# A change to a kernel

A Trainium2 kernel in raw Bass. Each change is traced through the code before it is run; then its result is given, and at the end why.

## The inputs

From the reference program:

~~~python
kernel_name = 'mk_perceiver_d1_seqx_r8_c4ef7a'
~~~

The reference program's inputs, by name, type and shape:

~~~text
x: float32 [32, 64, 128]
ctx_1024: float32 [32, 128, 128]
mask_SxS2_ik0: int32 [64, 128]
L0_xattn_Wq: float32 [128, 128]
L0_xattn_bq: float32 [128]
L0_xattn_Wk: float32 [128, 128]
L0_xattn_bk: float32 [128]
L0_xattn_Wv: float32 [128, 128]
L0_xattn_bv: float32 [128]
L0_xattn_Wo: float32 [128, 128]
L0_xattn_bo: float32 [128]
L0_attn_A: float32 [32]
L0_attn_Wb: float32 [128, 32]
L0_attn_bb: float32 [32]
L0_attn_Wc: float32 [32, 128]
L0_attn_bc: float32 [128]
L0_attn_Wd: float32 [128, 128]
L0_attn_bd: float32 [128]
L0_attn_Wdelta: float32 [128, 32]
L0_attn_bdelta: float32 [32]
L0_ffn_routers: float32 [4, 128, 16]
L0_ffn_W1: float32 [16, 128, 512]
L0_ffn_W2: float32 [16, 512, 128]
~~~

## The kernel

This version passes the check below. Parts that the changes do not touch are left out, as marked.

~~~python
from contextlib import ExitStack
import concourse.bass as bass
from concourse import mybir
P = 128
F32 = mybir.dt.float32
BF16 = mybir.dt.bfloat16
I32 = mybir.dt.int32
ACT = mybir.ActivationFunctionType
ALU = mybir.AluOpType
AX = mybir.AxisListType.X
EPS = 1e-5
MASKED = -1e30
# ... lines 13 to 15 left out
def perceiver_block(nc, x, ctx, mask, Wq, bq, Wk, bk, Wv, bv, Wo, bo, A, Wb, bb, Wc, bc, Wd, bd,
                    Wdelta, bdelta, routers, W1, W2, out):
    B, S, D = x.shape
    T = ctx.shape[1]
    HD = D // HEADS
    H = A.shape[0]
    L, _, E = routers.shape
    FF = W1.shape[2]
    N = B * S
    NT = N // P
# ... lines 26 to 29 left out
    PIECES = NT + E - 1
    PC = 32
    FC = FF // P
    FIRST = 4
    ADDED = NT - 6
    PARTS = [(0, 4), (4, 7), (7, 10), (10, 13), (13, 16)]
    HALVES = [(0, 8), (8, 16)]
    assert D == P and T == P and S * 2 == P and NG == 4 and E == 16 and L % 2 == 0
    x_t = x.rearrange("b s d -> (b s) d").rearrange("(t p) d -> p t d", p=P)
    ctx_t = ctx.rearrange("b t d -> t b d")
    ROW = 132
    LG = E
    WW = LG + D
    OLD, GATE, ID = D, D + 1, D + 2
# ... lines 44 to 49 left out
    with ExitStack() as stack:
# ... lines 51 to 55 left out
        wq, wk, wv, wo, wd = (sb(n, [P, D]) for n in ("wq", "wk", "wv", "wo", "wd"))
        wdl, wb = sb("wdl", [D, H]), sb("wb", [D, H])
        wc_own = sb("wc_own", [P, NG, D])
# ... lines 59 to 61 left out
        rt = sb("rt", [P, L, E])
        bqc, bkc = sb("bqc", [P, 1]), sb("bkc", [P, 1])
        bvr, bor, bcr, bdr = (sb(n, [P, D]) for n in ("bvr", "bor", "bcr", "bdr"))
# ... lines 65 to 86 left out
        xs = sb("xs", [P, NT, D])
        cur = sb("cur", [P, NT, D])
# ... lines 89 to 94 left out
        xln = sb("xln", [P, 2, D])
        cx = sb("cx", [P, 2, BT, D])
# ... lines 97 to 100 left out
        bvr2 = sb("bvr2", [P, BT * D])
# ... lines 102 to 109 left out
        ex, eq, nth, rk = (sb(n, [P, 256]) for n in ("ex", "eq", "nth", "rk"))
        ohb = sb("ohb", [P, 256], BF16)
        nmx, mx, sm, place, hop, counts, ends, shift = (
            sb(n, [P, 16]) for n in ("nmx", "mx", "sm", "place", "hop", "counts", "ends", "shift"))
        place_i, source_i, token_i = (sb(n, [P, NT], I32) for n in ("place_i", "source_i", "token_i"))
        expert_at, piece_at = (sb(n, [P, NT]) for n in ("expert_at", "piece_at"))
        xin = sb("xin", [P, NT, ROW])
        sums = [sb(f"sums{i}", [P, NT, LG + ROW]) for i in range(2)]
        yrows = [rows[:, :, LG:LG + ROW] for rows in sums]
        zero_rows = sb("zero_rows", [P, 4 * ROW])
        starts, token = sb("starts", [P, E]), sb("token", [P, NT])
        row_i, tile_i = sb("row_i", [P, NT], I32), sb("tile_i", [P, NT], I32)
        vals = sb("vals", [P, NT, 2], BF16)
        oht = sb("oht", [P, NT, NT], BF16)
        carried = sb("carried", [P, NT, 2, NT], BF16)
        ohr = sb("ohr", [P, NT, P], BF16)
        wpiece = sb("wpiece", [P, PC])
        end_i = sb("end_i", [1, E], I32)
        first_piece = sb("first_piece", [1, E])
        pcmp = sb("pcmp", [1, PC, E - 1])
        pexp, pexp_tile = sb("pexp", [1, PC]), sb("pexp_tile", [1, PC])
        piece_expert = sb("piece_expert", [1, PC], I32)
        piece_tile = sb("piece_tile", [1, PC], I32)
        xT = vm[:].rearrange("p u n x -> p (u n x)")[:, 0:N]
        th, hh, w1_piece = pp[:, 0:2, :], pp[:, 2:4, :], ppT[:, 0:2, :]
        w2_routed = cur[:].rearrange("p t d -> p (t d)").rearrange("p (n l e) -> p n l e", l=L - 2, e=E)
        ends_cmp = curT[:, 0:NT * E].rearrange("p (k e) -> p k e", e=E)
        jump = curT[:, NT * E:2 * NT * E].rearrange("p (k e) -> p k e", e=E)
        piece_hot = curT[:, 2 * NT * E:4 * NT * E].rearrange("p (j k) -> p j k", k=NT)
        w2T = [pp[:, u, :] if u < 4 else ppT[:, u - 2, :] for u in (0, 1, 2, 3, 4, 5, 0, 1, 2, 3, 4, 5, 0, 1, 4, 5)]
        flip_bank = [banks[b] for b in (6, 7, 6, 7, 5, 6, 0, 1, 2, 3, 7, 0, 5, 6, 7, 4)]
        names = """x_first_loaded x_loaded w_loaded later_loaded w1_loaded w2_loaded stored rows_stored
            consts_pool consts_late consts_dve consts_mm dve_step act_step
            stats_ready sqrt_ready offset_ready ln_even ln_odd
            xln_ready tr_done a_evac qk_done v_done qk_evac v_evac qm_ready exp_done
# ... lines 145 to 151 stand in the diff
        s = dict(zip(names, [sem(n) for n in names]))
        ctx_loaded = [sem(f"ctx_loaded{u}") for u in range(2)]
        scored = [sem(f"scored{r}") for r in range(4)]
        x2_gathered = [sem(f"x2_gathered{t}") for t in range(NT)]
        gathered = [sem(f"gathered{t}") for t in range(NT)]
        rowsT_evac = [sem(f"rowsT_evac{q}") for q in range(4)]
        attention_weights = [
            (wk[:], Wk), (wv[:], Wv), (wq[:], Wq), (mask_i[0:S, :], mask), (mask_i[S:P, :], mask), (bqc[:], col(bq)), (bkc[:], col(bk)),
            (bvr[:], bv.partition_broadcast(P)), (wo[:], Wo), (bor[:], bo.partition_broadcast(P))]
        later_weights = [
            (wdl[:], Wdelta), (wb[:], Wb), (wd[:], Wd), (rt[:], routers.rearrange("l d e -> d l e")),
            (bcr[:], bc.partition_broadcast(P)), (bdr[:], bd.partition_broadcast(P))]
        later_weights += [(dst[g * H:(g + 1) * H, :], src) for g in range(NG)
                          for dst, src in ((wc_own[:, g, :], Wc), (bdl4, col(bdelta)), (bb4, col(bb)),
                                           (a4, col(A)))]
        W_ATT = 16 * len(attention_weights)
        W_LATER = 16 * len(later_weights)
        assert len(later_weights) <= 3 * (NT - 4)
        def each_tile(body):
            for t in range(NT):
                body(t, t % 2, first=t == 0, last=t == NT - 1)
        def parts(r):
            return HALVES if r == 0 else PARTS
        def nth_part(r, b):
            return b + 1 + (0 if r == 0 else len(HALVES) + (r - 1) * len(PARTS))
        def nth_placed(r, b):
            return b + 1 + (r - 1) * len(PARTS)
        def rank_bank(b):
            return banks[2] if b == len(PARTS) - 1 else banks[5]
        logits_bank = banks[4], banks[7]
        def experts(a, z):
            return slice(a * E, z * E)
        def ending(tile):
            return [b for b, (a, z) in enumerate(PARTS) if z - 1 == tile]
        def piece_steps(step):
            for i in range(PIECES + 2):
# ... lines 188 to 199 left out
        def _(sp):
# ... lines 201 to 224 left out
            sp.wait_ge(s["zeros_ready"], 1)
# ... lines 226 to 229 left out
            sp.dma_start(out_t, xs[:]).then_inc(s["x2_stored"], 16)
# ... lines 231 to 233 left out
            sp.wait_ge(s["x2_stored"], 16)
        @block.gpsimd
        def _(pool):
# ... lines 237 to 252 left out
            for c in range(2):
                g.tensor_tensor(pair_rows[:, c * S:(c + 1) * S], ident[:, 0:S], ident[:, S:P], ALU.add)
# ... lines 255 to 279 left out
            def queries(t, u):
# ... lines 281 to 284 left out
                for b in range(BT):
                    last = g.tensor_tensor(
                        qm[:, u, b, :, :], qT[:, u, b * S:(b + 1) * S].unsqueeze(1).broadcast_to([P, 4, S]),
                        own_head[:].unsqueeze(2).broadcast_to([P, 4, S]), ALU.mult)
# ... lines 289 to 291 left out
            def xln_tile(t, u):
                if t >= 2:
                    pool.wait_ge(s["tr_done"], t - 1)
                g.tensor_scalar(xln[:, u, :], tile_of(t), mean[:, ds(t, 1)], rstd[:, ds(t, 1)],
                                ALU.subtract, ALU.mult).then_inc(s["xln_ready"], 1)
            def add_out_bias(t):
                pool.wait_ge(s["xln_ready"], t + 1)
                g.tensor_tensor(tile_of(t), tile_of(t), bor[:], ALU.add).then_inc(s["xo_ready"], 1)
# ... lines 300 to 320 left out
            g.memset(zero_rows[:], 0.0).then_inc(s["zeros_ready"], 1)
# ... lines 322 to 325 left out
            g.tensor_tensor(xs[:], xs[:], bcr[:].unsqueeze(1).broadcast_to([P, NT, D]), ALU.add) \
                .then_inc(s["xb_ready"], 1)
            g.memset(sums[1][:, :, 0:LG], 0.0)
            g.memset(yrows[1][:, :, D:ROW], 1.0).then_inc(s["yrow_consts"], 1)
            pool.wait_ge(s["yrow_consts"], 1)
            g.tensor_copy(yrows[1][:, :, ID], sorted_pos[:]).then_inc(s["ids_ready"], 1)
            pool.wait_ge(s["ids_ready"], 1)
            def scatter_rows(r):
                for b, (a, z) in enumerate(parts(r)):
                    pool.wait_ge(s["place_ready"], nth_placed(r, b))
                    for t in range(a, z):
                        g.indirect_dma_start(
                            out=region,
                            out_offset=bass.IndirectOffsetOnAxis(ap=place_i[:, t:t + 1], axis=0),
                            in_=yrows[(r + 1) % 2][:, t, :], in_offset=None).then_inc(s["scattered"], 16)
            def gather_rows(layer):
                for t in range(NT):
                    if t == 0 and layer == 0:
                        pool.wait_ge(s["source_ready"], 1)
                        pool.wait_ge(s["rows_stored"], 16)
                    elif t == 0:
                        pool.wait_ge(s["source_ready"], 2 * layer)
                        pool.wait_ge(s["scattered"], layer * 16 * NT)
                    elif t >= 4:
                        if t == 4 and layer > 0:
                            pool.wait_ge(s["source_ready"], 2 * layer + 1)
                        pool.wait_ge(s["xT_mm"], layer * NT + t - 3)
                    g.indirect_dma_start(
                        out=xin[:, t, :], out_offset=None, in_=token_rows if layer == 0 else region,
                        in_offset=bass.IndirectOffsetOnAxis(ap=source_i[:, t:t + 1], axis=0)) \
                        .then_inc(gathered[t], 16)
            def carry_ids(layer):
                for t in range(NT):
                    pool.wait_ge(gathered[t], (layer + 1) * 16)
                g.tensor_copy(yrows[layer % 2][:, :, OLD:ID + 1:2], xin[:, :, GATE:ID + 1]) \
                    .then_inc(s["ids_ready"], 1)
                g.memset(sums[(layer + 1) % 2][:], 0.0).then_inc(s["y_zeroed"], 1)
                pool.wait_ge(s["ids_ready"], layer + 2)
                pool.wait_ge(s["y_zeroed"], layer + 2)
            def finish_rows():
                for t in range(NT):
                    pool.wait_ge(gathered[t], L * 16)
                g.tensor_copy(token_i[:], xin[:, :, ID]).then_inc(s["token_ready"], 1)
                pool.wait_ge(s["token_ready"], 1)
                pool.wait_ge(s["x2_stored"], 16)
                for t in range(ADDED, NT):
                    pool.wait_ge(s["y_ready"], (L - 1) * PIECES + t)
                    g.indirect_dma_start(
                        out=yrows[0][:, t, 0:D], out_offset=None, in_=out_rows,
# ... lines 375 to 386 stand in the diff
                pool.wait_ge(s["out_scattered"], 16 * NT)
            pool.wait_ge(s["oht_ready"], 1)
            for n in range(2):
                last = g.tensor_tensor(carried[:, :, n, :], oht[:],
                                       vals[:, :, n:n + 1].broadcast_to([P, NT, NT]), ALU.mult)
            last.then_inc(s["carried_ready"], 1)
            for layer in range(L):
                gather_rows(layer)
                if layer + 1 < L:
                    carry_ids(layer)
                    if layer == 0:
                        pool.wait_ge(s["region_cleared"], 16 * E)
                    scatter_rows(layer + 1)
                else:
                    finish_rows()
        @block.scalar
        def _(act):
            a = nc.scalar
            def std_of(n, tiles):
                act.wait_ge(s["stats_ready"], n)
                a.activation(rstd[:, tiles], rstd[:, tiles], ACT.Sqrt).then_inc(s["sqrt_ready"], 1)
            def normalise_odd_quarters(nth, into):
                act.wait_ge(s["offset_ready"], nth + 1)
                for q in (1, 3):
                    for t in range(4 * q, 4 * q + 4):
                        last = a.activation(into[:, t, 0:D], xs[:, t, :], ACT.Identity, bias=offset[:, t:t + 1],
                                            scale=rstd[:, t:t + 1])
                    last.then_inc(s["ln_odd"], 1)
            step = [0]
            std_of(1, slice(0, FIRST))
            act.wait_ge(s["w_loaded"], W_ATT)
            a.mul(bqc[:], bqc[:], float(HD) ** -0.5).then_inc(s["act_step"], 1)
            step[0] += 1
            act.wait_ge(s["act_step"], step[0])
            def evac_qk(t, u):
                act.wait_ge(s["qk_done"], t + 1)
# ... lines 423 to 428 left out
                a.activation(qT[:, u, :], banks[7][:, 0:P], ACT.Identity, bias=bqc[:, 0:1],
                             scale=float(HD) ** -0.5)
                a.activation(kT[:, u, :], banks[7][:, P:3 * P], ACT.Identity, bias=bkc[:, 0:1],
                             scale=1.0).then_inc(s["qk_evac"], 1)
            def exp_scores(t, r, first):
# ... lines 434 to 437 left out
                for k in range(4):
                    last = a.activation(pp[:, r, k * T:(k + 1) * T], banks[r][:, k * T:(k + 1) * T],
                                        ACT.Exp, bias=nmax[:, r, k:k + 1], scale=1.0)
# ... lines 441 to 466 left out
            def evac_fold(e):
                act.wait_ge(s["slot_mm"], e + 1)
                folded = flip_bank[e][:, 0:FC * (L - 1) * E].rearrange("p (c r e) -> p c r e", c=FC, e=E)
                a.copy(w2_blocks[:, e * FC:(e + 1) * FC, 0:LG], folded[:, :, 0, :])
                a.copy(w2_routed[:, e * FC:(e + 1) * FC, :, :], folded[:, :, 1:L - 1, :]).then_inc(s["slot_evac"], 1)
# ... lines 472 to 487 left out
            a.activation(a_tmp[:, 1:2], a_tmp[:, 0:1], ACT.Exp, scale=-1.0)
            act.wait_ge(s["scan_mm"], 1)
            a.activation(sC[:], banks[4][:, :], ACT.Abs, bias=bdl4[:, 0:1]).then_inc(s["scan_abs"], 1)
            act.wait_ge(s["scan_abs"], 1)
            a.activation(sC[:], sC[:], ACT.Exp, scale=-1.0).then_inc(s["act_step"], 1)
            step[0] += 1
            act.wait_ge(s["act_step"], step[0])
            a.activation(sC[:], sC[:], ACT.Ln, bias=1.0)
            a.activation(a_tmp[:, 2:3], a_tmp[:, 1:2], ACT.Ln, bias=1.0).then_inc(s["scan_soft"], 1)
            evac_flip(2)
            evac_flip(3)
            act.wait_ge(s["scan_cum"], 1)
            a.activation(decay[:, :, 1:S + 1], sD[:].rearrange("p (b t) -> p b t", t=S), ACT.Exp,
                         scale=-1.0).then_inc(s["scan_exp"], 1)
            act.wait_ge(s["scan_b"], 1)
            a.activation(sA[:], sD[:], ACT.Exp).then_inc(s["scan_exp"], 1)
            evac_fold(2)
            for q in range(4):
                act.wait_ge(s["scan_out"], q + 1)
                a.copy(xs[:, 4 * q:4 * q + 4, :].rearrange("p t d -> p (t d)"), banks[q][:, :]) \
                    .then_inc(s["x2_ready"], 1)
            a.activation(a_tmp[:, 0:1], keep_any[:], ACT.Sqrt)
            evac_flip(4)
            evac_fold(3)
            std_of(4, slice(0, NT))
            normalise_odd_quarters(1, yrows[1])
            def exponentials(r, b):
                a0, z = parts(r)[b]
                if b < len(PARTS) - 1:
                    act.wait_ge(s["rmax_ready"], nth_part(r, b))
                else:
                    act.wait_ge(s["rmax_early"], r)
                if r == 0:
                    last = a.activation(ex[:, experts(a0, z)], ex[:, experts(a0, z)], ACT.Exp)
                else:
                    for t in range(a0, z):
# ... lines 524 to 530 stand in the diff
                a.copy(curT[:, q * 512:(q + 1) * 512], banks[q][:, :]).then_inc(rowsT_evac[q], 1)
            evac_fold(4)
            evac_flip(5)
            for b in range(2):
                exponentials(0, b)
            for e in range(6, 9):
                evac_flip(e)
            act.wait_ge(s["gates_ready"], 1)
            a.dma_start(token_rows.rearrange("(t p) d -> p t d", p=P), yrows[1]).then_inc(s["rows_stored"], 16)
            evac_fold(5)
            evac_flip(9)
            evac_fold(6)
            evac_flip(10)
            evac_fold(7)
            for e in range(11, E):
                evac_flip(e)
                evac_fold(e - 3)
            def one_layer(layer):
                routes = layer + 1 < L
                act.wait_ge(s["pieces_ready"], layer + 1)
                def step(i):
                    if i < PIECES:
                        e = entry(piece_expert, i, mybir.EngineType.Activation, E - 1)
                        if i >= 2:
                            act.wait_ge(s["h_mm"], layer * PIECES + (i - 1))
                        a.copy(w1_piece[:, i % 2, :], w1[:, ds(e * FF, FF)]).then_inc(s["w1_staged"], 1)
                    if i < NT:
                        act.wait_ge(s["xT_mm"], layer * NT + (i + 1))
                        a.copy(xT[:, i * P:(i + 1) * P], banks[i % 2][:, 0:P]).then_inc(s["xT_evac"], 1)
                    if 0 <= i - 1 < PIECES:
                        j = i - 1
                        act.wait_ge(s["h_mm"], layer * PIECES + (j + 1))
                        if j >= 2:
                            act.wait_ge(s["h_ready"], layer * PIECES + (j - 1))
                        a.activation(th[:, j % 2, :], banks[2 + j % 2][:, :], ACT.Tanh, scale=0.5) \
                            .then_inc(s["tanh_done"], 1)
# ... lines 567 to 574 left out
                if layer + 2 < L:
                    a.copy(w2_blocks[:, :, 0:LG], w2_routed[:, :, layer, :]).then_inc(s["slot_ready"], 1)
            act.wait_ge(s["w1_loaded"], 16 * E)
            for layer in range(L):
                one_layer(layer)
        @block.tensor
        def _(pe):
            mm = nc.tensor.matmul
            pe.wait_ge(s["consts_pool"], 3)
            def transposes_in(t, u):
# ... lines 585 to 588 left out
                elif t >= 2:
# ... lines 590 to 603 left out
            def project_v(t, u):
                if t == 0:
                    pe.wait_ge(s["a_evac"], 2)
                elif t == 1:
# ... lines 608 to 610 left out
                for b in range(BT):
                    last = mm(banks[5][:, b * D:(b + 1) * D], aT[:, u, (1 + b) * P:(2 + b) * P], wv[:],
# ... lines 613 to 632 left out
            def transpose_probs(t, r):
# ... lines 634 to 636 left out
                elif r == 0 and t >= 1:
                    pe.wait_ge(s["pt_evac_act"], 2 * t)
                elif r == 1:
# ... lines 640 to 643 left out
                elif r == 2:
# ... lines 645 to 712 left out
            def transpose_tiles(tiles, wait_for_quarter):
                for q in range(4):
                    wait_for_quarter(q)
                    for k in range(4):
                        last = nc.tensor.transpose(banks[q][:, k * P:(k + 1) * P], tiles[:, 4 * q + k, 0:D],
# ... lines 718 to 724 left out
            def fold(e):
                pe.wait_ge(s["w2T_evac"], e + 1)
                routers_of_sums = rt[:, 1:L, :].rearrange("p l e -> p (l e)")
                cols = (L - 1) * E
# ... lines 729 to 772 left out
            def ranks_at_once():
# ... lines 774 to 782 left out
                last.then_inc(s["rank_mm"], 1)
            def invert():
                pe.wait_ge(s["carried_ready"], 1)
                for k in range(NT):
                    if k % (NT // 2) == 0:
                        pe.wait_ge(s["inv_in"], k // (NT // 2) + 1)
                    last = mm(banks[4][:, 0:2 * NT], ohr[:, k, :],
                              carried[:, k, :, :].rearrange("p v j -> p (v j)"), start=(k == 0), stop=(k == NT - 1))
                last.then_inc(s["inv_done"], 1)
            def ranks(r, b):
# ... lines 793 to 799 left out
                if b >= 1:
                    pe.wait_ge(s["place_ready"], nth_placed(r, b - 1))
# ... lines 802 to 811 left out
            def logits(t, b):
                mm(logits_bank[b][:, experts(t, t + 1)], curT[:, t * P:(t + 1) * P], rt[:, 0, :],
                   start=True, stop=True).then_inc(s["logits_done"], 1)
            pe.wait_ge(s["slot_evac"], 4)
            transpose_tiles(yrows[1], lambda q: wait_normalised(pe, 1, q))
            for q in range(4):
                pe.wait_ge(rowsT_evac[q], 1)
                for t in range(4 * q, 4 * q + 4):
                    logits(t, q // 2)
            for e in range(6, 9):
                flip(e)
            pe.wait_ge(s["slot_evac"], 5)
            ranks_at_once()
            fold(5)
            flip(9)
            fold(6)
            flip(10)
            fold(7)
            pe.wait_ge(s["slot_evac"], 7)
            flip(11)
            fold(8)
            invert()
            flip(12)
            fold(9)
            flip(13)
            fold(10)
            pe.wait_ge(s["slot_evac"], 11)
            flip(14)
            fold(11)
            pe.wait_ge(s["source_ready"], 1)
            flip(15)
            fold(12)
            pe.wait_ge(s["slot_evac"], 12)
            def one_layer(layer):
                routes = layer + 1 < L
                r = layer + 1
                pe.wait_ge(s["pieces_ready"], layer + 1)
                def count(j):
                    return layer * PIECES + j
# ... lines 851 to 860 stand in the diff
                            .then_inc(s["xT_mm"], 1)
                def step(i):
                    if i != 1:
                        transpose_x(i)
                    if layer == 0 and i == 0:
                        fold(E - 3)
                    if 0 <= i - 1 < PIECES:
                        j = i - 1
                        if j < NT:
                            pe.wait_ge(s["xT_evac"], layer * NT + (j + 1))
                        pe.wait_ge(s["w1_staged"], count(j + 1))
                        if j >= 2:
                            pe.wait_ge(s["h_ready"], count(j - 1))
                        for c in range(FC):
                            last = mm(banks[2 + j % 2][:, c * P:(c + 1) * P],
                                      w1_piece[:, j % 2, c * P:(c + 1) * P], xT[:, ds(tile_of[j] * P, P)],
                                      start=True, stop=True)
                            if c == 1 and i < PIECES:
                                tile_of.append(entry(piece_tile, i, mybir.EngineType.PE, NT - 1))
                        last.then_inc(s["h_mm"], 1)
                    if i == 1:
                        transpose_x(i)
                    if layer == 0 and i in (1, 2):
                        fold(E - 3 + i)
                    elif i in (1, 2):
                        stay_warm(banks[7], 3)
                    if 0 <= i - 2 < PIECES:
                        j = i - 2
                        e = entry(piece_expert, j, mybir.EngineType.PE, E - 1)
                        pe.wait_ge(s["h_ready"], count(j + 1))
                        if j >= 2:
                            pe.wait_ge(s["y_ready"], count(j - 1))
                        elif layer == 0 and j == 0:
                            pe.wait_ge(s["slot_evac"], E)
                        elif routes and j == 0:
                            pe.wait_ge(s["slot_ready"], layer)
# ... lines 897 to 908 left out
            for layer in range(L):
                one_layer(layer)
        @block.vector
        def _(dve):
            v = nc.vector
            step = [0]
            def link(ins):
                ins.then_inc(s["dve_step"], 1)
                step[0] += 1
                dve.wait_ge(s["dve_step"], step[0])
# ... lines 919 to 921 left out
            def finish_stats(n, done, tiles):
                dve.wait_ge(s["x_stats"], done)
                m, gap, r = mean[:, tiles], half_gap[:, tiles], rstd[:, tiles]
                v.tensor_tensor(m, st[:, tiles, 1], st[:, tiles, 4], ALU.add)
                v.tensor_tensor(gap, st[:, tiles, 1], st[:, tiles, 4], ALU.subtract)
                link(v.tensor_tensor(r, st[:, tiles, 2], st[:, tiles, 5], ALU.add))
                v.tensor_scalar(m, m, 0.5, None, ALU.mult)
                v.tensor_tensor(gap, gap, gap, ALU.mult)
                link(v.tensor_scalar(r, r, 1.0 / D, EPS, ALU.mult, ALU.add))
                v.scalar_tensor_tensor(r, gap, 0.25, r, ALU.mult, ALU.add).then_inc(s["stats_ready"], 1)
# ... lines 932 to 935 left out
            def normalise_even_quarters(into):
                v.scalar_tensor_tensor(offset[:], mean[:], -1.0, rstd[:], ALU.mult, ALU.mult) \
                    .then_inc(s["offset_ready"], 1)
                for q in (0, 2):
                    for t in range(4 * q, 4 * q + 4):
                        last = normalise(into[:, t, 0:D], t)
                    last.then_inc(s["ln_even"], 1)
            def normalise(out, t):
                return v.tensor_scalar(out, xs[:, ds(t, 1), :].rearrange("p a d -> p (a d)"),
                                       mean[:, ds(t, 1)],
                                       rstd[:, ds(t, 1)], ALU.subtract, ALU.mult)
# ... lines 947 to 950 left out
            def make_masks():
                dve.wait_ge(s["consts_pool"], 3)
                v.tensor_reduce(out=own_head[:], in_=head_of[:].rearrange("p (g j) -> p j g", j=4), axis=AX,
                                op=ALU.add).then_inc(s["consts_dve"], 1)
                dve.wait_ge(s["w_loaded"], W_ATT)
                for b in range(BT):
                    v.tensor_copy(bvr2[:, b * D:(b + 1) * D], bvr[:])
                v.tensor_scalar(mask_bias[:], mask_i[:], 0.0, MASKED, ALU.is_equal, ALU.mult)
                link(v.tensor_scalar(keep[:], mask_i[:], 0.0, None, ALU.not_equal))
                v.tensor_reduce(out=keep_any[:], in_=keep[:], axis=AX, op=ALU.max).then_inc(s["consts_dve"], 1)
            def values_evac(t, u):
# ... lines 962 to 964 left out
                v.tensor_tensor(vm[:, t % 3, :, :].rearrange("p n (j x) -> p n j x", x=40)[:, :, :, 0:HD],
                                banks[5][:, 0:BT * D].rearrange("p (n j d) -> p n j d", j=4, d=HD),
                                bvr2[:].rearrange("p (n j d) -> p n j d", j=4, d=HD), ALU.add) \
                    .then_inc(s["v_evac"], 1)
            def scores_max(t, r, first):
# ... lines 970 to 972 left out
                v.tensor_reduce(out=nmax[:, r, :], in_=banks[r][:, :].rearrange("p (k t) -> p k t", k=4),
                                axis=AX, op=ALU.max, negate=True).then_inc(s["nmax_ready"], 1)
# ... lines 975 to 985 left out
            def attention_out(t, u):
# ... lines 987 to 991 left out
                v.tensor_tensor(attnT[:, u, :], banks[6][:, 0:P], rden[:], ALU.mult).then_inc(s["attn_ready"], 1)
            def residual(t, u):
# ... lines 994 to 996 left out
                v.scalar_tensor_tensor(xt, banks[7][:, 3 * P:4 * P], keep_any[:, 0:1], xt, ALU.mult, ALU.add) \
# ... lines 998 to 1033 left out
            link(v.tensor_tensor(bcr[:], bcr[:], bdr[:], ALU.add))
# ... lines 1035 to 1041 left out
            link(v.tensor_scalar(sA[:], banks[4][:, :], bdl4[:, 0:1], 0.0, ALU.add, ALU.max))
            link(v.tensor_scalar(a_tmp[:, 3:4], a4[:], 0.0, None, ALU.max))
            dve.wait_ge(s["scan_soft"], 1)
            link(v.tensor_tensor(a4[:], a_tmp[:, 2:3], a_tmp[:, 3:4], ALU.add))
            link(v.tensor_tensor(sA[:], sA[:], sC[:], ALU.add))
            link(v.tensor_scalar(sB[:], sA[:], a4[:, 0:1], -1.0, ALU.mult, ALU.mult))
            link(v.tensor_tensor_scan(sD[:], not_first[:], sB[:], 0.0, ALU.mult, ALU.add))
            v.tensor_scalar(sD[:], sD[:], -20.0, 20.0, ALU.max, ALU.min).then_inc(s["scan_cum"], 1)
            dve.wait_ge(s["scan_mm"], 2)
            v.scalar_tensor_tensor(sB[:], banks[5][:, :], bb4[:, 0:1], sA[:], ALU.add, ALU.mult) \
                .then_inc(s["scan_b"], 1)
            dve.wait_ge(s["scan_b"], 1)
            dve.wait_ge(s["scan_exp"], 1)
            link(v.tensor_tensor(sB[:].rearrange("p (b t) -> p b t", t=S),
                                 sB[:].rearrange("p (b t) -> p b t", t=S), decay[:, :, 0:S], ALU.mult))
            link(v.tensor_tensor_scan(sC[:], not_first[:], sB[:], 0.0, ALU.mult, ALU.add))
            dve.wait_ge(s["scan_exp"], 2)
            v.tensor_tensor(sC[:], sC[:], sA[:], ALU.mult).then_inc(s["scan_h"], 1)
            for q in range(4):
                dve.wait_ge(s["x2_ready"], q + 1)
                for t in range(4 * q, 4 * q + 4):
                    tile_stats(t)
            finish_stats(4, 3 * NT, slice(0, NT))
            invert_std(4, slice(0, NT))
            normalise_even_quarters(yrows[1])
            def by_expert(ap):
                return ap.rearrange("p (k e) -> p k e", e=E)
            def over_e(ap, n):
                return ap.unsqueeze(2).broadcast_to([P, n, E])
            def over_k(ap, n):
                return ap.unsqueeze(1).broadcast_to([P, n, E])
            def largest(r, b, early=0):
                a, z = parts(r)[b]
                if b == len(PARTS) - 1:
                    a, z = (a, z - 1) if early else (z - 1, z)
                if r == 0:
                    dve.wait_ge(s["logits_done"], z)
                    logits = by_expert(logits_bank[b][:, experts(a, z)])
# ... lines 1080 to 1089 stand in the diff
                a, z = parts(r)[b]
                n, cols = z - a, experts(a, z)
                dve.wait_ge(s["ex_ready"], nth_part(r, b))
                link(v.tensor_reduce(out=mx[:, a:z], in_=by_expert(ex[:, cols]), axis=AX, op=ALU.max))
                link(v.tensor_tensor(by_expert(eq[:, cols]), by_expert(ex[:, cols]), over_e(mx[:, a:z], n),
                                     ALU.is_equal))
                link(v.tensor_tensor_scan(nth[:, cols], not_first16[:, cols], eq[:, cols], 0.0, ALU.mult, ALU.add))
                v.scalar_tensor_tensor(ohb[:, cols], nth[:, cols], 1.0, eq[:, cols], ALU.is_equal, ALU.mult) \
                    .then_inc(s["oh_ready"], 1)
            def weigh(r, b):
                a, z = parts(r)[b]
                link(v.tensor_reduce(out=sm[:, a:z], in_=by_expert(ex[:, experts(a, z)]), axis=AX, op=ALU.add))
                link(v.reciprocal(sm[:, a:z], sm[:, a:z]))
                v.scalar_tensor_tensor(yrows[(r + 1) % 2][:, a:z, GATE], mx[:, a:z], 0.5, sm[:, a:z],
                                       ALU.mult, ALU.mult)
            def weigh_at_once():
                link(v.tensor_reduce(out=sm[:], in_=by_expert(ex[:]), axis=AX, op=ALU.add))
                link(v.reciprocal(sm[:], sm[:]))
                dve.wait_ge(s["ids_ready"], 1)
                v.scalar_tensor_tensor(yrows[1][:, :, GATE], mx[:], 0.5, sm[:], ALU.mult, ALU.mult) \
                    .then_inc(s["gates_ready"], 1)
            def put(r, b):
                a, z = PARTS[b]
                dve.wait_ge(s["rank_done"], nth_placed(r, b))
                link(v.tensor_tensor(rk[:, experts(a, z)], rank_bank(b)[:, experts(a, z)], ohb[:, experts(a, z)],
                                     ALU.mult))
                link(v.tensor_reduce(out=place[:, a:z], in_=by_expert(rk[:, experts(a, z)]), axis=AX, op=ALU.add))
                v.tensor_copy(place_i[:, a:z], place[:, a:z]).then_inc(s["place_ready"], 1)
            def sources(a, z):
                n = z - a
                link(v.tensor_tensor(ends_cmp[:, a:z, :], over_e(sorted_pos[:, a:z], n), over_k(ends[:], n),
                                     ALU.is_ge))
                link(v.tensor_tensor(jump[:, a:z, :], ends_cmp[:, a:z, :], over_k(shift[:], n), ALU.mult))
# ... lines 1123 to 1132 stand in the diff
                                          ALU.mult, ALU.add))
                link(v.tensor_tensor(starts[:], ends[:], banks[5][:, NT * E:(NT + 1) * E], ALU.subtract))
                link(v.tensor_tensor(by_expert(rk[:]), by_expert(banks[5][:, 0:NT * E]), over_k(starts[:], NT),
                                     ALU.add))
                link(v.tensor_tensor(rk[:], rk[:], ohb[:], ALU.mult))
                link(v.tensor_reduce(out=place[:], in_=by_expert(rk[:]), axis=AX, op=ALU.add))
                link(v.tensor_copy(place_i[:], place[:]))
                v.tensor_scalar(row_i[:], place_i[:], P - 1, None, ALU.bitwise_and)
                link(v.tensor_scalar(tile_i[:], place_i[:], P.bit_length() - 1, None, ALU.logical_shift_right))
                v.tensor_tensor(oht[:], iota_r[:, 0:NT].unsqueeze(1).broadcast_to([P, NT, NT]),
                                tile_i[:].unsqueeze(2).broadcast_to([P, NT, NT]), ALU.is_equal) \
                    .then_inc(s["oht_ready"], 1)
                for half in range(2):
                    a = slice(half * NT // 2, (half + 1) * NT // 2)
                    v.tensor_tensor(ohr[:, a, :], iota_r[:].unsqueeze(1).broadcast_to([P, NT // 2, P]),
                                    row_i[:, a].unsqueeze(2).broadcast_to([P, NT // 2, P]), ALU.is_equal) \
                        .then_inc(s["inv_in"], 1)
                link(v.tensor_tensor(ends_cmp, over_e(sorted_pos[:], NT), over_k(ends[:], NT), ALU.is_ge))
                dve.wait_ge(s["inv_done"], 1)
                inv = banks[4][:, 0:2 * NT].rearrange("p (v j) -> p v j", v=2)
                link(v.tensor_copy(token[:], inv[:, 0, :]))
                v.tensor_tensor(source_i[:], inv[:, 1, :], token[:], ALU.add).then_inc(s["source_ready"], 1)
            def begin_layer(layer):
                if layer == 0:
                    find_tokens()
                else:
                    link(v.tensor_tensor(counts[:], banks[2][:, NT * E:(NT + 1) * E], region_at[:], ALU.subtract))
                    v.tensor_scalar(shift[:], counts[:], -1.0, float(N), ALU.mult, ALU.add)
                    link(v.tensor_tensor_scan(ends[:], ones[:, 0:E], counts[:], 0.0, ALU.mult, ALU.add))
                    sources(0, 4)
                link(v.tensor_copy(end_i[:], ends[0:1, :]))
                link(v.tensor_scalar(end_i[:], end_i[:], P.bit_length() - 1, None, ALU.logical_shift_right))
                link(v.tensor_tensor(first_piece[:], end_i[:], iota_e1[:], ALU.add))
                link(v.tensor_tensor(pcmp[:], iota_j[0:1, :].unsqueeze(2).broadcast_to([1, PC, E - 1]),
                                     first_piece[:, 0:E - 1].unsqueeze(1).broadcast_to([1, PC, E - 1]),
                                     ALU.is_ge))
                link(v.tensor_reduce(out=pexp[:], in_=pcmp[:], axis=AX, op=ALU.add))
                v.tensor_copy(piece_expert[:], pexp[:])
                link(v.tensor_tensor(pexp_tile[:], iota_j[0:1, :], pexp[:], ALU.subtract))
                v.tensor_scalar(piece_tile[:], pexp_tile[:], float(NT - 1), None, ALU.min) \
                    .then_inc(s["pieces_ready"], 1)
                if layer > 0:
                    sources(4, NT)
                link(v.tensor_reduce(out=expert_at[:], in_=ends_cmp, axis=AX, op=ALU.add))
# ... lines 1177 to 1187 stand in the diff
                begin_layer(layer)
                def count(j):
# ... lines 1190 to 1206 stand in the diff
                        if j >= 2:
# ... lines 1208 to 1219 stand in the diff
                        first = 0 if routes else LG
                        sorted_tile = sums[layer % 2][:, ds(tile_of, 1), first:WW].rearrange("p a d -> p (a d)")
                        v.scalar_tensor_tensor(sorted_tile, banks[6 + j % 2][:, first:WW], wpiece[:, j:j + 1],
                                               sorted_tile, ALU.mult, ALU.add).then_inc(s["y_ready"], 1)
                    if routes:
                        for b in ending(i - 17):
                            largest(r, b)
                        for b in ending(i - 18):
                            choose(r, b)
# ... lines 1229 to 1235 stand in the diff
                    choose(r, 4)
                    weigh(r, 4)
                    put(r, 4)
            for q in (1, 3):
                dve.wait_ge(s["t_done"], 4 + q + 1)
                v.tensor_copy(curT[:, q * 512:(q + 1) * 512], banks[q][:, :]).then_inc(rowsT_evac[q], 1)
            largest(0, 0)
            largest(0, 1)
            choose(0, 0)
            choose(0, 1)
            weigh_at_once()
            for layer in range(L):
                one_layer(layer)
_INS = ['x', 'ctx_1024', 'mask_SxS2_ik0', 'L0_xattn_Wq', 'L0_xattn_bq', 'L0_xattn_Wk', 'L0_xattn_bk',
        'L0_xattn_Wv', 'L0_xattn_bv', 'L0_xattn_Wo', 'L0_xattn_bo', 'L0_attn_A', 'L0_attn_Wb',
        'L0_attn_bb', 'L0_attn_Wc', 'L0_attn_bc', 'L0_attn_Wd', 'L0_attn_bd', 'L0_attn_Wdelta',
        'L0_attn_bdelta', 'L0_ffn_routers', 'L0_ffn_W1', 'L0_ffn_W2']
def kernel(**inputs):
    import numpy as _np
    import concourse.bacc as _bacc
    from concourse import mybir as _mybir
    from concourse.bass_utils import run_bass_kernel_spmd as _run
    nc = _bacc.Bacc("TRN2", target_bir_lowering=False, num_devices=1)
    arrays, args = {}, []
    for name in _INS:
        a = _np.ascontiguousarray(inputs[name])
        arrays[f"in_{name}_dram"] = a
        args.append(nc.dram_tensor(f"in_{name}_dram", a.shape, _mybir.dt.from_np(a.dtype), kind="ExternalInput").ap())
    shape = inputs["x"].shape
    args.append(nc.dram_tensor("out_0_dram", shape, _mybir.dt.from_np(_np.dtype("float32")), kind="ExternalOutput").ap())
    perceiver_block(nc, *args)
    r = _run(nc, [arrays], core_ids=[0])
    return r.results[0]["out_0_dram"]
~~~

## The check

Each version is built for the chip and then run in the instruction-level simulator with its race detector on. The run must end, and the outputs must be finite and agree with the reference within bounds. A version can fail by a data race, a semaphore race, a deadlock, NaN or inf, wrong values, a read of memory that it has not written, or a refusal by the build. The simulator fills memory that was never written with NaN and refuses most reads of bytes that still belong to an earlier tile.

## Change 1, to the kernel above

~~~diff
--- before.py
+++ after.py
@@ -145,7 +145,7 @@
             pt_done pt_evac_dve pt_evac_act od_done attn_ready wo_done x_updated x_stats xb_ready
             t_done t_evac scan_mm scan_abs scan_soft scan_cum scan_b scan_exp scan_h scan_out x2_ready
             yrow_consts region_cleared y_zeroed ids_ready logits_done rmax_early rmax_ready ex_ready oh_ready rank_done
-            place_ready source_ready pieces_ready scaled scattered x2_stored zeros_ready gates_ready rank_mm oht_ready inv_in carried_ready inv_done token_ready out_row out_scattered
+            place_ready source_ready pieces_ready pieces_weighed scattered x2_stored zeros_ready gates_ready rank_mm oht_ready inv_in carried_ready inv_done token_ready out_row out_scattered
             nmax_ready xo_ready rden_ready rstd_ready
             waited_alone w2T_mm w2T_evac slot_mm slot_evac slot_ready xT_mm xT_evac w1_staged h_mm tanh_done h_ready y_mm y_ready
             """.split()
@@ -375,12 +375,12 @@
                         in_offset=bass.IndirectOffsetOnAxis(ap=token_i[:, t:t + 1], axis=0)) \
                         .then_inc(x2_gathered[t], 16)
                 for t in range(ADDED):
-                    pool.wait_ge(s["out_row"], t + 1)
+                    pool.wait_ge(s["y_ready"], (L - 1) * PIECES + t + E)
                     g.indirect_dma_start(
                         out=out_rows, out_offset=bass.IndirectOffsetOnAxis(ap=token_i[:, t:t + 1], axis=0),
-                        in_=yrows[0][:, t, 0:D], in_offset=None, compute_op=ALU.add).then_inc(s["out_scattered"], 16)
+                        in_=yrows[1][:, t, 0:D], in_offset=None, compute_op=ALU.add).then_inc(s["out_scattered"], 16)
                 for t in range(ADDED, NT):
-                    pool.wait_ge(s["out_row"], t + 1)
+                    pool.wait_ge(s["out_row"], t - ADDED + 1)
                     g.indirect_dma_start(
                         out=out_rows, out_offset=bass.IndirectOffsetOnAxis(ap=token_i[:, t:t + 1], axis=0),
                         in_=yrows[0][:, t, 0:D], in_offset=None).then_inc(s["out_scattered"], 16)
@@ -524,7 +524,7 @@
                         if t == NT - 1:
                             act.wait_ge(s["rmax_ready"], nth_part(r, b))
                         last = a.activation(ex[:, experts(t, t + 1)], sums[(r + 1) % 2][:, t, 0:LG],
-                                            ACT.Exp, bias=nmx[:, t:t + 1], scale=xin[:, t, GATE:GATE + 1])
+                                            ACT.Exp, bias=nmx[:, t:t + 1], scale=1.0)
                 last.then_inc(s["ex_ready"], 1)
             for q in (0, 2):
                 act.wait_ge(s["t_done"], 4 + q + 1)
@@ -851,10 +851,7 @@
                 tile_of = [entry(piece_tile, 0, mybir.EngineType.PE, NT - 1)]
                 def transpose_x(i):
                     if i < NT:
-                        if layer == 0:
-                            pe.wait_ge(gathered[i], 16)
-                        else:
-                            pe.wait_ge(s["scaled"], (layer - 1) * NT + i + 1)
+                        pe.wait_ge(gathered[i], (layer + 1) * 16)
                         if i >= 2:
                             pe.wait_ge(s["xT_evac"], layer * NT + (i - 1))
                         nc.tensor.transpose(banks[i % 2][:, 0:P], xin[:, i, 0:D], ident[:]) \
@@ -1080,10 +1077,9 @@
                 else:
                     dve.wait_ge(s["y_ready"], (r - 1) * PIECES + z - 1 + E)
                     logits = sums[(r + 1) % 2][:, a:z, 0:LG]
-                link(v.tensor_reduce(out=nmx[:, a:z], in_=logits, axis=AX, op=ALU.max, negate=True))
-                if r > 0:
-                    last = v.tensor_tensor(nmx[:, a:z], nmx[:, a:z], xin[:, a:z, GATE], ALU.mult)
-                else:
+                last = v.tensor_reduce(out=nmx[:, a:z], in_=logits, axis=AX, op=ALU.max, negate=True)
+                if r == 0:
+                    link(last)
                     last = v.tensor_tensor(by_expert(ex[:, experts(a, z)]), logits, over_e(nmx[:, a:z], z - a), ALU.add)
                 last.then_inc(s["rmax_early" if early else "rmax_ready"], 1)
             def choose(r, b):
@@ -1123,10 +1119,15 @@
                 link(v.tensor_reduce(out=hop[:, a:z], in_=jump[:, a:z, :], axis=AX, op=ALU.add))
                 v.tensor_tensor(source_i[:, a:z], hop[:, a:z], sorted_pos[:, a:z], ALU.add) \
                     .then_inc(s["source_ready"], 1)
-            def scale(layer, t):
+            def weigh_pieces(layer, t):
                 dve.wait_ge(gathered[t], (layer + 1) * 16)
-                v.tensor_scalar(xin[:, t, 0:D], xin[:, t, 0:D], xin[:, t, OLD:OLD + 1], None, ALU.mult) \
-                    .then_inc(s["scaled"], 1)
+                gate = xin[:, t, GATE:GATE + 1]
+                if t == 0:
+                    ins = v.tensor_scalar(wpiece[:], piece_hot[:, :, t], gate, None, ALU.mult)
+                else:
+                    dve.wait_ge(s["pieces_weighed"], layer * NT + t)
+                    ins = v.scalar_tensor_tensor(wpiece[:], piece_hot[:, :, t], gate, wpiece[:], ALU.mult, ALU.add)
+                ins.then_inc(s["pieces_weighed"], 1)
             def find_tokens():
                 dve.wait_ge(s["rank_mm"], 1)
                 link(v.tensor_tensor_scan(ends[:], ones[:, 0:E], banks[5][:, NT * E:(NT + 1) * E], 0.0,
@@ -1177,11 +1178,7 @@
                 link(v.tensor_tensor(piece_at[:], expert_at[:], iota_r[:, 0:NT], ALU.add))
                 link(v.tensor_tensor(piece_hot, iota_j[:].unsqueeze(2).broadcast_to([P, PC, NT]),
                                      piece_at[:].unsqueeze(1).broadcast_to([P, PC, NT]), ALU.is_equal))
-                link(v.tensor_reduce(out=wpiece[:], in_=piece_hot, axis=AX, op=ALU.add))
                 dve.wait_ge(s["y_zeroed"], layer + 1)
-                if layer > 0:
-                    scale(layer, 0)
-                    scale(layer, 1)
             def one_layer(layer):
                 routes = layer + 1 < L
                 r = layer + 1
@@ -1190,17 +1187,10 @@
                     return layer * PIECES + j
                 def finish(t):
                     dve.wait_ge(s["y_ready"], count(t + E))
-                    if t >= ADDED:
-                        dve.wait_ge(x2_gathered[t], 16)
-                        v.scalar_tensor_tensor(yrows[0][:, t, 0:D], yrows[layer % 2][:, t, 0:D],
-                                               xin[:, t, GATE:GATE + 1], yrows[0][:, t, 0:D], ALU.mult, ALU.add) \
-                            .then_inc(s["out_row"], 1)
-                    else:
-                        v.tensor_scalar(yrows[0][:, t, 0:D], yrows[layer % 2][:, t, 0:D], xin[:, t, GATE:GATE + 1],
-                                        None, ALU.mult).then_inc(s["out_row"], 1)
+                    dve.wait_ge(x2_gathered[t], 16)
+                    v.tensor_tensor(yrows[0][:, t, 0:D], yrows[layer % 2][:, t, 0:D], yrows[0][:, t, 0:D], ALU.add) \
+                        .then_inc(s["out_row"], 1)
                 def step(i):
-                    if layer > 0 and i + 2 < NT:
-                        scale(layer, i + 2)
                     if 0 <= i - 1 < PIECES:
                         j = i - 1
                         dve.wait_ge(s["tanh_done"], count(j + 1))
@@ -1208,12 +1198,15 @@
                             dve.wait_ge(s["y_mm"], count(j - 1))
                         v.scalar_tensor_tensor(hh[:, j % 2, :], th[:, j % 2, :], 1.0, banks[2 + j % 2][:, :],
                                                ALU.add, ALU.mult).then_inc(s["h_ready"], 1)
+                    if 0 <= i - 1 < NT:
+                        weigh_pieces(layer, i - 1)
                     if routes and i == PIECES + 1:
                         put(r, 3)
                         largest(r, 4, early=1)
                     if 0 <= i - 2 < PIECES:
                         j = i - 2
                         tile_of = entry(piece_tile, j, mybir.EngineType.DVE, NT - 1)
+                        dve.wait_ge(s["pieces_weighed"], layer * NT + min(j + 1, NT))
                         dve.wait_ge(s["y_mm"], count(j + 1))
                         if j >= 1:
                             dve.wait_ge(s["y_ready"], count(j))
@@ -1229,7 +1222,7 @@
                             weigh(r, b)
                         for b in ending(i - 20) if i <= PIECES else []:
                             put(r, b)
-                    elif 0 <= i - 17 < NT:
+                    elif ADDED <= i - 17 < NT:
                         finish(i - 17)
                 piece_steps(step)
                 if routes:
~~~

### Trace

1. Hunks in order.
 - Names: semaphore `scaled` becomes `pieces_weighed`.
 - Pool `finish_rows`: tiles below ADDED wait on `y_ready` and add from `yrows[1]`; later tiles wait `out_row` from 1.
 - ACT `exponentials`: `scale` goes from the xin gate to 1.0.
 - PE `transpose_x`: waits `gathered[i]` in every layer.
 - DVE `largest`: the gate product on `nmx` is removed.
 - DVE `scale` becomes `weigh_pieces`, writing `wpiece` from `piece_hot` and `xin[:, t, GATE]`.
 - `begin_layer`: the reduce into `wpiece` and the two early `scale` calls go.
 - `finish`: a plain add, only for tiles from ADDED.
 - `step`: `weigh_pieces(layer, i - 1)` after `hh`, and a `pieces_weighed` wait before the accumulation into `sums`.

2. Arithmetic. Can one row meet two gates in a column of `wpiece`? `piece_at` is `expert_at` plus tile index; sorted experts do not decrease with k, so it strictly rises with k, and at most one k matches column j. So `wpiece[p, j]` becomes that row's gate or zero. Sums are now gated when accumulated, and the later product with OLD, GATE in `nmx`, GATE in Exp and GATE in `finish` are all dropped. The counts of multiplications agree: one gate per layer.

3. `finish_rows`. L is even, so layer L-1 accumulates in `sums[1]`, and `in_=yrows[1][:, t, 0:D]` names it. ADDED is 10. For t = 0 the wait is (L-1)*31 + 16, the count after pieces 0..15, which are all that can touch tile 0; for t = 9 it is +25, pieces 9..24. Each accumulation waits `y_ready` of its predecessor, so the count is exact. For t = 10..15 `out_row` needs 1..6, and `finish` runs for exactly those six tiles. These numbers fit.

4. Gather into `yrows[0][:, t, 0:D]` for t from 10 waits `y_ready`, then `finish(t)` waits `x2_gathered[t]` before adding. The accumulations of layer L-1 write only `sums[1]`, so none of them touches that destination. Closed by `dve.wait_ge(x2_gathered[t], 16)`.

5. PE and deadlock. Does the new DVE wait on `gathered[t]` close a cycle? At step i the DVE waits for tile i-1. Gather t >= 4 waits `xT_mm` at layer*NT + t - 3, so tile 15 needs twelve transposes, while the DVE at step 16 has already served the pieces before it. `source_ready` for t >= 4 comes from `sources(4, NT)` in `begin_layer`, issued earlier on the DVE. No cycle appears. `xin` is now written only by the gathers, so the transpose needs only `gathered[i]` at (layer+1)*16, which it has.

6. Rewrite of `xin` in the next layer. The gates are read by the DVE through step 16; next-layer gathers wait for `scattered` at all tiles, which follows the last `place_ready`, a later DVE instruction in that strict FIFO. Closed by `pool.wait_ge(s["scattered"], layer * 16 * NT)`.

7. `largest`. For r > 0 `last` is the reduce, with a single increment on `rmax_early` or `rmax_ready`; for r = 0 it is linked, then `last` is rebound to the add. ACT receives its `nmx` after the increment. Nothing open.

8. First writer of `wpiece`. At step 1, t = 0 writes all 32 columns with `tensor_scalar`; `piece_hot` was linked before. At step 2, t = 1 waits `pieces_weighed` >= layer*16 + 1 and rewrites `wpiece[:]`, all columns, in place. Chaining of successive weighings is closed by that wait.

9. Reader of `wpiece`. The accumulation reads `wpiece[:, j:j + 1]` as its pointer scalar. At step 2 the DVE order is: `hh` for j = 1; `weigh_pieces(layer, 1)`, writing `wpiece[:]` and raising `pieces_weighed` to layer*16 + 2; then, with j = 0, `dve.wait_ge(s["pieces_weighed"], layer * NT + min(j + 1, NT))`, which is layer*16 + 1; then the read of column 0. Does any wait require value 2 before that read?

10. The wait for 1 was already met before weighing 1 was issued, by its own wait at t = 1. The next waits are `y_mm` at count(1), from PE, which depends on `h_ready` and not on weighing 1; `y_ready` at count(j) applies only for j >= 1 and names the previous accumulation, issued before the current weighing. So the write of column 0 by weighing 1 and the read of column 0 by the next DVE arithmetic instruction are ordered by nothing but the queue.

11. Is queue order enough on this engine? The Trainium skill's VectorE page states that the pipeline drain does not make a same-engine read after write safe, and gives precisely a [P,1] per-partition scalar read stale when no semaphore stands between two consecutive instructions. The kernel's `link` and its `y_ready` wait follow that rule. The left-out `entry` loads a register; the printed lines show no completion wait from it.

12. Middle and last trips. Step 9: weighing 8 raises the count to 9, accumulation j = 7 waits for 8. Step 16: weighing 15 raises it to 16, j = 14 waits for 15. Step 17: j = 15 waits for 16 and no weighing is issued, so only from there is the read ordered. Fifteen accumulations per layer, j = 0..14, are exposed.

13. Do the values suffer? Weighing t = j+1 contributes zero to column j, as `piece_at` for tile j+1 is at least j+1. Old and new contents of column j agree, so the numbers would probably stay right. The accesses still overlap in bytes, and a detector judges overlap, not equality.

14. Weighing. Arithmetic, DRAM waits, gathers and cycles hold. The fault met first is the unordered write and read of `wpiece` at step 2 of layer 0, present on every schedule because the awaited value is one short of the newest full-width write. The forecast is a data race reported on `wpiece`; the remaining doubt is whether the detector counts same-engine pairs or the left-out `entry` lines order them.

Verdict before the run: it fails with a data race (chance of passing: 21 in 100).

### Result

The version failed with a data race.

~~~text
RaceCondition: Single-core race (core 0)
READ(wpiece) without proper synchronization with prior op WRITE(wpiece) which is DVE instruction #340, but this READ is only synchronized with DVE instructions through #338.
Prior Instruction I-14709 : DVE TensorScalarPtr wait:S[pieces_weighed]>=1 out=[dt.float32@wpiece_set:[[32, 128], [1, 32]]] in=[dt.float32@curT_set+513:[[2048, 128], [16, 32]], dt.float32@xin_set+261:[[2112, 128], [1, 1]], dt.float32@wpiece_set:[[32, 128], [1, 32]]] op0=AluOpType.mult reverse0=False op1=AluOpType.add reverse1=False apply_transpose=False is_tensor_scalar_addr=False is_scalar_tensor_tensor=True is_tensor_tensor_scan=False negate_second_output=False  update:S[pieces_weighed]++1
Current Instruction I-14721 : DVE TensorScalarPtr out=[dt.float32@sums0_set:R[DVE_tmp_14719][[2368, 128], [1, 144]]] in=[dt.float32@bank6_set:[[512, 128], [1, 144]], dt.float32@wpiece_set:[[32, 128], [1, 1]], dt.float32@sums0_set:R[DVE_tmp_14719][[2368, 128], [1, 144]]] op0=AluOpType.mult reverse0=False op1=AluOpType.add reverse1=False apply_transpose=False is_tensor_scalar_addr=False is_scalar_tensor_tensor=True is_tensor_tensor_scan=False negate_second_output=False  update:S[y_ready]++1
~~~

## Trying a fix

Steps 9 and 10 found this fault. The prior write, DVE #340, waits `pieces_weighed` >= 1, so it is weighing 1; the read of `wpiece` for `sums0` is synchronized only through #338, weighing 0. The awaited count must be `min(j + 2, NT)`, which covers the newest full-width write.

~~~diff
--- before.py
+++ after.py
@@ -1207,5 +1207,5 @@
                         j = i - 2
                         tile_of = entry(piece_tile, j, mybir.EngineType.DVE, NT - 1)
-                        dve.wait_ge(s["pieces_weighed"], layer * NT + min(j + 1, NT))
+                        dve.wait_ge(s["pieces_weighed"], layer * NT + min(j + 2, NT))
                         dve.wait_ge(s["y_mm"], count(j + 1))
                         if j >= 1:
~~~

At step i the newest weighing brings the count to layer * NT + min(i, NT), and i is j + 2, so each read now waits for the last write. That weighing is issued earlier on the DVE, so no deadlock follows. The next weighing overwrites `wpiece` after an accumulation read it, with only queue order between them; a write behind an earlier read should be accepted. That, and faults hidden until now in the last layer, are the remaining doubt. Chance of passing: 88 in 100.

The patched version failed with a data race.

~~~text
RaceCondition: Single-core race (core 0)
WRITE(wpiece) without proper synchronization with prior op READ(wpiece) which is DVE instruction #341, but this WRITE is only synchronized with DVE instructions through #340.
Prior Instruction I-14721 : DVE TensorScalarPtr out=[dt.float32@sums0_set:R[DVE_tmp_14719][[2368, 128], [1, 144]]] in=[dt.float32@bank6_set:[[512, 128], [1, 144]], dt.float32@wpiece_set:[[32, 128], [1, 1]], dt.float32@sums0_set:R[DVE_tmp_14719][[2368, 128], [1, 144]]] op0=AluOpType.mult reverse0=False op1=AluOpType.add reverse1=False apply_transpose=False is_tensor_scalar_addr=False is_scalar_tensor_tensor=True is_tensor_tensor_scan=False negate_second_output=False  update:S[y_ready]++1
[cut]
~~~

### A second try, on top of the first

The first cause was right: the read after the write is gone, and a hazard it hid shows. The patch fell short of the pair in the opposite direction. The prior operation, DVE #341, is accumulation j = 0 at step 2, reading a column of `wpiece`. The new write, whose own line is cut, is likely weighing 2 at step 3, which rewrites `wpiece[:]`. That weighing waits only `pieces_weighed` >= 2, so it is synchronized through #340, weighing 1. Its last reader is accumulation t - 2, which raises `y_ready` to layer * PIECES + t - 1, and nothing waits for that before the write. The change's in-place chaining omitted it for every t from 2. The weighing must supply this wait. At t = 1 the value is the previous layer's total, already awaited by `largest(r, 4)`, which also covers t = 0.

~~~diff
--- before.py
+++ after.py
@@ -1127,4 +1127,5 @@
                 else:
                     dve.wait_ge(s["pieces_weighed"], layer * NT + t)
+                    dve.wait_ge(s["y_ready"], layer * PIECES + t - 1)
                     ins = v.scalar_tensor_tensor(wpiece[:], piece_hot[:, :, t], gate, wpiece[:], ALU.mult, ALU.add)
                 ins.then_inc(s["pieces_weighed"], 1)
~~~

Weighing t now waits for the completion of accumulation t - 2, the newest reader of `wpiece`, and the earlier patch keeps each reader behind weighing j + 1. Both awaited increments come from DVE instructions issued earlier, so the new wait closes no cycle. For t = 2 it asks one accumulation, for t = 15 fourteen, as issued. Remaining risk: a fault in the last layer or the output scatter that these races hid. Chance of passing: 90 in 100.

The patched version passed the check.

The run confirms both waits together. It was not run on a chip. The run of the first try shows that this check needs the write-after-read wait, so the patch cures both pairs. It gives up the freedom of weighing t to start before accumulation t - 2 completes. At t = 1 the added wait is always met already. The first try's "a write behind an earlier read should be accepted" is false: the check rejected that pair.

## Why change 1 failed

Rule, from the first message and the VectorE page of the Trainium skill: order on the DVE queue does not order a write and a later overlapping read; a wait or an explicit drain must stand between them. Before the change, one linked reduce filled `wpiece` per layer, before any accumulation read it.

The run of the first try gives the opposite rule for this check: a rewrite needs a wait on the completion of the earlier read, or an explicit drain, too, here for t >= 2.

On a chip the skill page allows a stale read, but weighing j + 1 adds zero to column j, since `piece_at` is `expert_at` plus the tile index. The same holds for the rewrite: weighing t adds zero to column t - 2. Old and new values agree, so by the code's arithmetic only the checker objects to these pairs.

The trace in hindsight. The forecast was right, by the true cause. Steps 9 and 10 decided it, and step 12's recount of the exposed reads holds.

The result settles the doubts of step 14: the detector does count same-engine pairs, and the left-out `entry` lines, on which step 11 rested, do not order this one. It bears out step 13 that overlap is judged, not equality.

The trace did not raise the opposite direction, the rewrite for t >= 2 following the read by accumulation t - 2. The first try's run exposed it, and the patched version orders it as well.

To carry over. When a once-written table becomes one that is rewritten whole at each step of a DVE loop, check that each reader's wait names the newest full-width write issued before it, not just the write that filled its column, and that each rewrite waits for the earlier readers.
